# A change to a kernel

A Trainium2 kernel in raw Bass. Each change is traced through the code before it is run; then its result is given, and at the end why.

## The inputs

The reference program's inputs, by name, type and shape:

~~~text
L0_attn_hidden_states: float32 [4, 1024, 512]
L0_attn_Wq: float32 [512, 512]
L0_attn_Wk: float32 [512, 512]
L0_attn_Wv: float32 [512, 512]
L0_attn_Wo: float32 [512, 512]
L0_attn_bank_weights: float32 [16, 4]
L0_attn_memories: float32 [4, 16, 32, 32]
L0_attn_memory_norms: float32 [4, 16, 32]
L0_ffn_w_gate: float32 [512, 2048]
L0_ffn_w_up: float32 [512, 2048]
L0_ffn_w_down: float32 [2048, 512]
L0_c: float32 [4, 512]
L0_wmod: float32 [512, 3072]
~~~

## The kernel

This version passes the check below. Parts that the changes do not touch are left out, as marked.

~~~python
from contextlib import ExitStack
import concourse.bass as bass
from concourse import mybir
F32 = mybir.dt.float32
F32R = mybir.dt.float32r
BF16 = mybir.dt.bfloat16
ALU = mybir.AluOpType
ACT = mybir.ActivationFunctionType
AX_X = mybir.AxisListType.X
P = 128
D = 512
T = 512
S = T // P
SLOTS = 2
K = D // P
B = 4
NB = 4
DH = 32
HG = P // DH
J = 4
CH = 512
LN_EPS = 1e-5
NORM_EPS = 1e-6
X_RING = 3
SA, CA, GA, SB, CB, GB = range(6)
def adaln_kernel(nc, x, wqT, woT, bank_w, mem_hd, norm_hd, w_gate, w_up, w_down, cT, wmod, out):
    tokens = x.shape[0]
    NT = tokens // T
    TB = NT // B
# ... lines 30 to 33 left out
    x1_dram = nc.dram_tensor("x1_scratch", (tokens, D), F32, kind="Internal").ap()
    acc_dram = nc.dram_tensor("acc_scratch", (tokens, D), F32, kind="Internal").ap()
    h2_dram = nc.dram_tensor("h2T_scratch", (NT, P, K * T), F32, kind="Internal").ap()
    gate_dram = nc.dram_tensor("gates_scratch", (2, B, D), F32, kind="Internal").ap()
    def tiled(dram):
        return dram.rearrange("(t p s) d -> t p s d", p=P, s=S)
    x_t, x1_t, acc_t, out_t = tiled(x), tiled(x1_dram), tiled(acc_dram), tiled(out)
    with ExitStack() as ctx:
        def sem(name):
            return ctx.enter_context(nc.semaphore(name))
        bank = [ctx.enter_context(nc.psum_tensor(f"bank{i}", [P, 512], F32)) for i in range(8)]
        w_raw = ctx.enter_context(nc.sbuf_tensor("w_raw", [P, K * CH], F32))
        with ExitStack() as phase_a:
            def sba(name, shape, dt=F32):
                return phase_a.enter_context(nc.sbuf_tensor(name, shape, dt))
            wq_hi = sba("wq_hi", [P, K, D], F32R)
            wq_lo = sba("wq_lo", [P, K, D], F32R)
            h1_hi = sba("h1_hi", [P, K, T], F32R)
            h1_lo = sba("h1_lo", [P, K, T], F32R)
            xn1 = sba("xn1", [P, S, D])
            h1_full = sba("h1_full", [P, 2, T])
            exp_q = sba("exp_q", [P, 2, T])
            x_ring = sba("x_ring", [P, X_RING, S, D])
# ... lines 57 to 62 left out
            with ExitStack() as setup_only:
                wmod_sb = setup_only.enter_context(nc.sbuf_tensor("wmod_sb", [P, 2, K, D], F32))
            banks_r = [banks_r0, sba("banks_r1", [P, K, NB, P])]
# ... lines 66 to 68 left out
            attn_scaled = sba("attn_scaled", [P, D])
            wo_hi = sba("wo_hi", [P, K, D], F32R)
            wo_lo = sba("wo_lo", [P, K, D], F32R)
            ga_all = sba("ga_all", [P, B, D])
            mem_raw = sba("mem_raw", [P, K, NB, DH])
            xn2 = sba("xn2", [P, S, D])
            h2_full = sba("h2_full", [P, K, T])
            ident = sba("ident", [P, P])
            ones = sba("ones", [P, P])
            norm_raw = sba("norm_raw", [P, K, NB])
            norm_bd = sba("norm_bd", [P, K, NB, HG])
            bank_sb = sba("bank_sb", [P, K * HG, NB])
            bank_red = sba("bank_red", [P, K * HG])
            active_sum = sba("active_sum", [P, NB])
            bank_gate = sba("bank_gate", [P, K, NB, HG])
            inv_norm = sba("inv_norm", [P, 2, K * NB * HG])
            cT_sb = sba("cT_sb", [P, K, B])
# ... lines 86 to 91 stand in the diff
            ln_sd = sba("ln_sd", [P, 2, S])
            ln_rstd = sba("ln_rstd", [P, 2, S])
            ln_shift = sba("ln_shift", [P, 2, S])
        def sbb(name, shape, dt=F32):
            return ctx.enter_context(nc.sbuf_tensor(name, shape, dt))
        def in_halves(name, shape):
            return [sbb(f"{name}_hi", shape, F32R), sbb(f"{name}_lo", shape, F32R)]
        gate_w, up_w, down_w = [None] * SLOTS, [None] * SLOTS, [None] * SLOTS
        gate_w[0] = in_halves("gate_w0", [P, K, J, P])
        up_w[0] = in_halves("up_w0", [P, K, J, P])
        h2_raw = sbb("h2_raw", [P, K, T])
        h2_hi = sbb("h2_hi", [P, K, T], F32R)
        h2_lo = sbb("h2_lo", [P, K, T], F32R)
        over_x1 = sbb("over_x1", [P, 2, S, D])
# ... lines 106 to 108 left out
        pair_hi = sbb("pair_hi", [P, 2, T])
        pair_lo = sbb("pair_lo", [P, 2, T])
        first_wins = sbb("first_wins", [P, 2, T], BF16)
        both_of = sbb("both_of", [P, 2, T], BF16)
        one_each = sbb("one_each", [P, 1, T], BF16)
        keep = sbb("keep", [P, J, T], BF16)
        hs_hi = sbb("hs_hi", [P, J, T], F32R)
        hs_lo = sbb("hs_lo", [P, J, T], F32R)
        y = over_x1[:, 0]
        over_x1_rest = over_x1[:, 1]
        gb_row = over_x1_rest[:, 0]
        ffn_scaled = over_x1_rest[:, 1:3]
        gate_w[1] = in_halves("gate_w1", [P, K, J, P])
# ... lines 122 to 135 stand in the diff
        var_done, sd_done, rstd_done, shift_done = (
            [sem(f"{name}{i + 1}") for i in range(2)] for name in ("var_done", "sd_done", "rstd_done", "shift_done"))
        xn1_done, t1_done, h1_full_done, h1_hi_done, h1_lo_done = map(sem, (
            "xn1_done", "t1_done", "h1_full_done", "h1_hi_done", "h1_lo_done"))
        q_done, exp_done, neg_done, sigma_done, sigma_hi_done, sigma_lo_done = map(sem, (
            "q_done", "exp_done", "neg_done", "sigma_done", "sigma_hi_done", "sigma_lo_done"))
        norm_done, clip_done, recip_done, r_done = map(sem, ("norm_done", "clip_done", "recip_done", "r_done"))
        banks_done, banks_r_done, half_sum_done, comb_done = map(sem, (
            "banks_done", "banks_r_done", "half_sum_done", "comb_done"))
        combT_done, combT_hi_done, combT_lo_done = map(sem, ("combT_done", "combT_hi_done", "combT_lo_done"))
        wo_done, attn_scaled_done, x1_done = map(sem, ("wo_done", "attn_scaled_done", "x1_done"))
        xn2_done, t2_done, h2_full_done = map(sem, ("xn2_done", "t2_done", "h2_full_done"))
        w_in = [sem(f"w_in{i}") for i in range(3 * CHUNKS)]
        w_hi_done, w_lo_dve, w_lo_pool = map(sem, ("w_hi_done", "w_lo_dve", "w_lo_pool"))
        h2_in, h2_hi_done, h2_lo_done = map(sem, ("h2_in", "h2_hi_done", "h2_lo_done"))
        gate_done, up_done, silu_done, h_done, abs_done = map(sem, (
            "gate_done", "up_done", "silu_done", "h_done", "abs_done"))
        mask_step, kept_done, hs_hi_done, hs_lo_done, down_done = map(sem, (
            "mask_step", "kept_done", "hs_hi_done", "hs_lo_done", "down_done"))
        y_in, y_scaled, y_done, y_out = map(sem, ("y_in", "y_scaled", "y_done", "y_out"))
# ... lines 156 to 169 left out
        SPLITS = [(0, 0), (0, 1), (1, 0), (1, 1), (0, 2), (1, 2),
                  (2, 0), (2, 1), (3, 0), (3, 1), (2, 2), (3, 2)]
        RANK = {cm: i for i, cm in enumerate(SPLITS)}
        DVE_SPLITS = 4
        def w_lo_wait(eng, cm):
            if RANK[cm] < DVE_SPLITS:
                eng.wait_ge(w_lo_dve, RANK[cm] + 1)
            else:
                eng.wait_ge(w_lo_pool, RANK[cm] + 1 - DVE_SPLITS)
        def place(t):
            return (t + 1) % X_RING
        @block.sync
        def _(sp):
# ... lines 183 to 210 stand in the diff
            def store_h2(t):
                sp.wait_ge(h2_full_done, 4 * t + 4)
                sp.dma_start(h2_dram[t].rearrange("p (k n) -> p k n", k=K), h2_full[:]).then_inc(h2_out, 16)
            def load_w(cm):
                sp.dma_start(w_stage(*cm), w_dram(*cm)).then_inc(w_in[RANK[cm]], 16)
            for t in range(1, NT):
                if t == NT - 1:
                    sp.wait_ge(sigma_done, 4 * NT)
                    sp.wait_ge(x1_out, 16 * (t - 1))
                    sp.dma_start(h2_raw[:], h2_dram[0].rearrange("p (k n) -> p k n", k=K)).then_inc(h2_in, 16)
                store_x1(t - 1)
                if t + 2 < NT:
                    sp.wait_ge(xn2_done, 4 * t)
                    sp.wait_ge(x1_out, 16 * t)
                    sp.dma_start(x_ring[:, place(t + 2)], x_t[t + 2]).then_inc(x_in[place(t + 2)], 16)
# ... lines 226 to 279 left out
            load_y(acc_t, 0)
            with sp.Fori(NT + 1, NT2 - 1) as t:
                sp.wait_ge(h2_lo_done, 4 * t + 4)
                sp.dma_start(h2_raw[:], h2_dram[t - NT + 1].rearrange("p (k n) -> p k n", k=K)).then_inc(h2_in, 16)
                store_y(out_t, t - NT - 1, t - 1)
                load_y(acc_t, t - NT)
            t = NT2 - 1
            store_y(out_t, NT - 2, t - 1)
            load_y(acc_t, NT - 1)
            store_y(out_t, NT - 1, t)
        @block.gpsimd
        def _(pool):
            nc.gpsimd.memset(ident[:], 0.0).then_inc(ident_zero, 1)
# ... lines 293 to 300 stand in the diff
                    nc.gpsimd.tensor_tensor(sigma_lo[:, g], sigma[:, g], sigma_hi[:, g].bitcast(F32),
                                            ALU.subtract).then_inc(sigma_lo_done, 1)
            def h2_low(t2):
                for k in range(K):
                    pool.wait_ge(h2_hi_done, 4 * t2 + k + 1)
                    nc.gpsimd.tensor_tensor(h2_lo[:, k], h2_raw[:, k], h2_hi[:, k].bitcast(F32),
                                            ALU.subtract).then_inc(h2_lo_done, 1)
            def tile(t, first=False, last=False):
                for s in range(S):
                    u = 4 * t + s
                    r = banks_r[s % 2]
                    pool.wait_ge(banks_r_done, 4 * u + 4)
                    nc.gpsimd.tensor_tensor(r[:, :, 0:2], r[:, :, 0:2], r[:, :, 2:4],
                                            ALU.add).then_inc(half_sum_done, 1)
                    pool.wait_ge(half_sum_done, u + 1)
                    if not (first and s == 0):
                        pool.wait_ge(combT_done, u)
                    nc.gpsimd.tensor_tensor(combined[:], r[:, :, 0], r[:, :, 1],
                                            ALU.add).then_inc(comb_done, 1)
                    if last and s == 1:
                        h2_low(0)
# ... lines 322 to 327 stand in the diff
            tile(NT - 1, last=True)
            def split_w(cm):
                hi, lo, raw = w_split_views(*cm)
                pool.wait_ge(w_hi_done, RANK[cm] + 1)
                nc.gpsimd.tensor_tensor(lo[:], raw, hi[:].bitcast(F32), ALU.subtract).then_inc(w_lo_pool, 1)
            def hs_low(n):
                for j in range(J):
                    pool.wait_ge(hs_hi_done, 4 * n + j + 1)
                    nc.gpsimd.tensor_tensor(hs_lo[:, j], h_abs[:, j], hs_hi[:, j].bitcast(F32),
                                            ALU.subtract).then_inc(hs_lo_done, 1)
            def tile_b(t2, last=False):
                hs_low(2 * t2 - 1)
                hs_low(2 * t2)
# ... lines 341 to 367 left out
        def _(act):
            act.wait_ge(small_in, 16)
            nc.scalar.activation(silu_c[:], cT_sb[:], ACT.Silu).then_inc(silu_c_ready, 1)
            def normalize(t, which, dst, done):
                act.wait_ge(shift_done[which], t + 1)
                for s in range(S):
                    nc.scalar.activation(dst[:, s], x_ring[:, place(t), s], ACT.Identity,
                                         bias=ln_shift[:, which, s:s + 1],
                                         scale=ln_rstd[:, which, s:s + 1]).then_inc(done, 1)
            def ln_sqrt(t, which):
                act.wait_ge(var_done[which], t + 1)
                nc.scalar.activation(ln_sd[:, which], ln_var[:, which], ACT.Sqrt).then_inc(sd_done[which], 1)
            def h1_split(t, first=False):
                def full(k):
# ... lines 382 to 385 left out
                    nc.scalar.activation(h1_full[:, k % 2], bank[6 + k % 2][:], ACT.Identity,
                                         bias=mods[:, 0, k, bass.ds(b, 1)] if not first else mods[:, 0, k, 0:1],
                                         scale=mods[:, 1, k, bass.ds(b, 1)] if not first else mods[:, 1, k, 0:1]
                                         ).then_inc(h1_full_done, 1)
                def hi(k):
                    act.wait_ge(h1_full_done, 4 * t + k + 1)
                    nc.scalar.activation(h1_hi[:, k], h1_full[:, k % 2], ACT.Copy).then_inc(h1_hi_done, 1)
# ... lines 393 to 402 left out
            def h2_affine(t, first=False, blocks=range(K)):
                b = t // TB
                for k in blocks:
# ... lines 406 to 408 left out
                    nc.scalar.activation(h2_full[:, k], bank[6 + k % 2][:], ACT.Identity,
                                         bias=mods[:, 2, k, bass.ds(b, 1)],
                                         scale=mods[:, 3, k, bass.ds(b, 1)]).then_inc(h2_full_done, 1)
            def sigma_exp(t, g, first=False):
                act.wait_ge(q_done, 4 * t + g + 1)
                if not (first and g < 2):
                    act.wait_ge(sigma_done, 4 * t + g - 1)
                nc.scalar.activation(exp_q[:, g % 2], bank[g][:], ACT.Relu, scale=-1.0).then_inc(neg_done, 1)
                act.wait_ge(neg_done, 4 * t + g + 1)
                nc.scalar.activation(exp_q[:, g % 2], exp_q[:, g % 2], ACT.Exp, scale=-1.0).then_inc(exp_done, 1)
            def sigma_high(t, g):
                act.wait_ge(sigma_done, 4 * t + g + 1)
                nc.scalar.activation(sigma_hi[:, g], sigma[:, g], ACT.Copy).then_inc(sigma_hi_done, 1)
            def sigma_all(t, first=False, between=lambda: None):
                sigma_exp(t, 0, first)
                between()
                sigma_exp(t, 1, first)
                sigma_high(t, 0)
                sigma_exp(t, 2)
                sigma_high(t, 1)
                sigma_exp(t, 3)
                sigma_high(t, 2)
                sigma_high(t, 3)
            def combT_high(u, par, warm=True):
                act.wait_ge(combT_done, u + 1)
                if warm:
# ... lines 435 to 454 stand in the diff
                    def transposed():
                        if not (first and s == 0):
                            combT_high(u - 1, (s - 1) % 2, warm=not (first and s <= 2))
                    if s == 0:
                        transposed()
# ... lines 460 to 465 stand in the diff
                            ln_sqrt(t - 1, 1)
                    if s == 2:
                        if not last:
                            h1_split(t + 1)
                        transposed()
                        if not first:
                            normalize(t - 1, 1, xn2, xn2_done)
                    if s == 3:
                        if not first:
                            h2_affine(t - 1, blocks=(0, 1))
                        transposed()
                    if last and s == 0:
# ... lines 478 to 487 left out
                else:
                    sigma_all(t + 1, between=h2_rest)
            def split_w(cm):
                hi, _, raw = w_split_views(*cm)
                act.wait_ge(w_in[RANK[cm]], 16)
                nc.scalar.activation(hi[:], raw, ACT.Copy).then_inc(w_hi_done, 1)
            def h2_high(t2):
                act.wait_ge(h2_in, 16 * (t2 + 1))
                for k in range(K):
                    nc.scalar.activation(h2_hi[:, k], h2_raw[:, k], ACT.Copy).then_inc(h2_hi_done, 1)
            tile(0, first=True)
            act.wait_ge(wa_lo, 1)
            act.wait_ge(mods_ready, 2)
# ... lines 501 to 504 left out
            def hs_high(n, first=False):
                if not first:
                    act.wait_ge(down_done, 4 * n)
                for j in range(J):
                    act.wait_ge(kept_done, 4 * n + j + 1)
                    nc.scalar.activation(hs_hi[:, j], h_abs[:, j], ACT.Copy).then_inc(hs_hi_done, 1)
            def silu(n, j, first=False):
# ... lines 512 to 514 left out
                nc.scalar.activation(silu_g[:, j % 2], bank[2 * (j % 2)][:], ACT.Silu).then_inc(silu_done, 1)
            def absolute(n, cc, j, first=False):
# ... lines 517 to 519 left out
                nc.scalar.activation(h_abs[:, j], h_act[:, cc, j], ACT.Abs).then_inc(abs_done, 1)
# ... lines 521 to 539 left out
            ln_sqrt(last_tile, 1)
            silu(0, 1, first=True)
            normalize(last_tile, 1, xn2, xn2_done)
# ... lines 543 to 585 left out
        def _(dve):
            chain = [0]
            def link(ins):
                chain[0] += 1
                ins.then_inc(setup_dve, 1)
                dve.wait_ge(setup_dve, chain[0])
            def ln_stats(t, which, s, done):
                nc.vector.bn_stats(ln_raw[:, which, s], x_ring[:, place(t), s]).then_inc(done, 1)
# ... lines 594 to 597 left out
            def ln_variance(which):
                ins = nc.vector.tensor_scalar(ln_var[:, which], ln_mv[:, which, :, 1], LN_EPS, None, ALU.add)
                ins.then_inc(var_done[which], 1)
            def ln_scalars(t, which):
                dve.wait_ge(sd_done[which], t + 1)
                nc.vector.reciprocal(ln_rstd[:, which], ln_sd[:, which]).then_inc(rstd_done[which], 1)
                dve.wait_ge(rstd_done[which], t + 1)
                nc.vector.scalar_tensor_tensor(out=ln_shift[:, which], in0=ln_mv[:, which, :, 0], scalar=-1.0,
                                               in1=ln_rstd[:, which], op0=ALU.mult,
                                               op1=ALU.mult).then_inc(shift_done[which], 1)
            def h1_low(t, blocks=range(K)):
                for k in blocks:
                    dve.wait_ge(h1_hi_done, 4 * t + k + 1)
                    nc.vector.tensor_tensor(h1_lo[:, k], h1_full[:, k % 2], h1_hi[:, k].bitcast(F32),
                                            ALU.subtract).then_inc(h1_lo_done, 1)
            def sigma_of(t, g):
                dve.wait_ge(exp_done, 4 * t + g + 1)
                nc.vector.scalar_tensor_tensor(out=sigma[:, g], in0=bank[g][:], scalar=0.0, in1=exp_q[:, g % 2],
                                               op0=ALU.max, op1=ALU.add).then_inc(sigma_done, 1)
            nc.vector.memset(ones[:], 1.0).then_inc(consts_ready, 1)
            nc.vector.memset(xn2[:], 0.0)
            link(nc.vector.memset(norm_bd[:], 0.0))
            dve.wait_ge(x_in[place(0)], 16)
            for s in range(S):
                ln_stats(0, 0, s, bn1_done)
# ... lines 623 to 636 stand in the diff
                for k in range(K):
# ... lines 638 to 645 stand in the diff
            dve.wait_ge(bank_exp, 1)
            link(nc.vector.tensor_reduce(bank_red[:], bank_sb[:], AX_X, ALU.add))
            link(nc.vector.reciprocal(bank_red[:], bank_red[:]))
            link(nc.vector.tensor_tensor(bank_sb[:], bank_sb[:],
                                         bank_red[:].unsqueeze(2).broadcast_to([P, K * HG, NB]), ALU.mult))
            dve.wait_ge(active_mm, 1)
            link(nc.vector.tensor_reduce(active_sum[:],
                                         bank[5][:, 0:K * NB].rearrange("p (k n) -> p n k", k=K), AX_X, ALU.add))
            link(nc.vector.tensor_scalar(active_sum[:], active_sum[:], NORM_EPS, None, ALU.is_ge))
            for k in range(K):
                ins = nc.vector.tensor_tensor(bank_gate[:, k],
                                              bank_sb[:, HG * k:HG * k + HG].rearrange("p h n -> p n h"),
                                              active_sum[:].unsqueeze(2).broadcast_to([P, NB, HG]), ALU.mult)
            link(ins)
            dve.wait_ge(wa_hi, 2)
# ... lines 661 to 681 stand in the diff
                nc.vector.tensor_tensor(attn_scaled[:], bank[4][:], ga_all[:, b], ALU.mult
                                        ).then_inc(attn_scaled_done, 1)
                dve.wait_ge(attn_scaled_done, u + 1)
                xs = x_ring[:, place(tp), sp_]
                nc.vector.tensor_tensor(xs, xs, attn_scaled[:], ALU.add).then_inc(x1_done, 1)
                dve.wait_ge(x1_done, u + 1)
                ln_stats(tp, 1, sp_, bn2_done)
            def combT_low(u, par):
                dve.wait_ge(combT_hi_done, u + 1)
                nc.vector.tensor_tensor(combT_lo[par][:].rearrange("p k n -> p (k n)"), bank[5][:],
                                        combT_hi[par][:].rearrange("p k n -> p (k n)").bitcast(F32),
                                        ALU.subtract).then_inc(combT_lo_done, 1)
            def split_w_low(cm):
                hi, lo, raw = w_split_views(*cm)
                dve.wait_ge(w_hi_done, RANK[cm] + 1)
                nc.vector.tensor_tensor(lo[:], raw, hi[:].bitcast(F32), ALU.subtract).then_inc(w_lo_dve, 1)
            def scale_banks(u, s, first=False, between=lambda: None):
# ... lines 699 to 702 left out
                nc.vector.tensor_scalar(inv, bank[6][:, 0:K * NB * HG], NORM_EPS, None,
                                        ALU.max).then_inc(clip_done, 1)
                between()
                dve.wait_ge(clip_done, u + 1)
                nc.vector.reciprocal(inv, inv).then_inc(recip_done, 1)
                dve.wait_ge(recip_done, u + 1)
                nc.vector.tensor_tensor(inv, inv, bank_gate[:].rearrange("p k n h -> p (k n h)"),
                                        ALU.mult).then_inc(r_done, 1)
                dve.wait_ge(r_done, u + 1)
                for g in range(K):
                    dve.wait_ge(banks_done, 4 * u + g + 1)
                    r = inv[:, g * NB * HG:(g + 1) * NB * HG]
                    nc.vector.tensor_tensor(
                        banks_r[s % 2][:, g].rearrange("p n (h e) -> p (n h) e", h=HG),
                        bank[g][:].rearrange("p (a e) -> p a e", e=DH),
                        r.unsqueeze(2).broadcast_to([P, NB * HG, DH]), ALU.mult).then_inc(banks_r_done, 1)
            def tile(t, x_wait=None, first=False, last=False):
# ... lines 720 to 746 left out
                scale_banks(u, 0, first, between=lambda: None if last else ln_scalars(t + 1, 0))
# ... lines 748 to 753 left out
                    ln_aggregate(t - 1, 1, ag2_done)
                    ln_variance(1)
                if last:
                    split_w_low(SPLITS[0])
                scale_banks(u + 2, 0, first, between=lambda: None if first else ln_scalars(t - 1, 1))
                if not last:
                    h1_low(t + 1, (0, 1))
                if first:
                    dve.wait_ge(ga_in, 16 * B)
                attn_rest(t, 0, u)
                if not last:
                    h1_low(t + 1, (2, 3))
                combT_low(u + 1, 1)
# ... lines 767 to 772 stand in the diff
                    nxt = 2 + i
                    fills = r + (1 + nxt // X_RING)
                    tile(r * X_RING + (1 + i), lambda: dve.wait_ge(x_in[place(nxt)], fills * 16))
            tile(NT - 1, last=True)
            def hidden_act(n, cc, j):
                dve.wait_ge(silu_done, 4 * n + j + 1)
                dve.wait_ge(up_done, 4 * n + j + 1)
                nc.vector.tensor_tensor(h_act[:, cc, j], bank[2 * (j % 2) + 1][:], silu_g[:, j % 2],
                                        ALU.mult).then_inc(h_done, 1)
            MASK_STEPS = 10
            def sparsify(n, cc):
                def step(ins):
                    ins.then_inc(mask_step, 1)
# ... lines 786 to 791 left out
                step(nc.vector.tensor_tensor(first_wins[:], even, odd, ALU.is_ge))
                done(2)
                step(nc.vector.tensor_tensor(both_of[:, 0], pair_lo[:, 0], pair_hi[:, 1], ALU.is_ge))
# ... lines 795 to 798 left out
                step(nc.vector.tensor_tensor(first_wins[:], first_wins[:],
                                             one_each[:].broadcast_to([P, 2, T]), ALU.mult))
                done(7)
                step(nc.vector.tensor_tensor(keep[:, 0:J:2], both_of[:], first_wins[:], ALU.add))
# ... lines 803 to 805 left out
                for j in range(J):
                    nc.vector.tensor_tensor(h_abs[:, j], keep[:, j], h_act[:, cc, j],
                                            ALU.mult).then_inc(kept_done, 1)
            def add_ffn(t2):
                dve.wait_ge(y_in, 32 * (t2 + 1))
                for s in range(S):
                    dve.wait_ge(down_done, 4 * (2 * t2 + 1) + s + 1)
                    nc.vector.tensor_tensor(ffn_scaled[:, s % 2], bank[4 + s][:], gb_row,
                                            ALU.mult).then_inc(y_scaled, 1)
                    dve.wait_ge(y_scaled, 4 * t2 + s + 1)
                    nc.vector.tensor_tensor(y[:, s], y[:, s], ffn_scaled[:, s % 2], ALU.add).then_inc(y_done, 1)
# ... lines 817 to 833 left out
            ln_scalars(NT - 1, 1)
            hidden_act(0, 0, 1)
            split_w_low(SPLITS[2])
            hidden_act(0, 0, 2)
            split_w_low(SPLITS[3])
            hidden_act(0, 0, 3)
            tile_b(0, first=True)
            with dve.Fori(1, NT2) as t2:
                tile_b(t2)
            add_ffn(NT2 - 1)
        @block.tensor
        def _(pe):
            def mm3(out_, stat, mov, start, stop):
# ... lines 847 to 864 stand in the diff
                                              ident[:])
                ins.then_inc(done, 1)
            def t1(t, k):
                if k == 0:
                    pe.wait_ge(xn1_done, 4 * t + 4)
                if k >= 2:
                    pe.wait_ge(h1_full_done, 4 * t + k - 1)
                ln_transpose(xn1, t, k, t1_done)
            def t2(t, k):
                if k == 0:
                    pe.wait_ge(xn2_done, 4 * t + 4)
                if k >= 2:
                    pe.wait_ge(h2_full_done, 4 * t + k - 1)
                ln_transpose(xn2, t, k, t2_done)
            def q_block(t, g, first=False):
                if not first:
                    pe.wait_ge(banks_r_done, 4 * (4 * t - 1) + g + 1)
                for k in range(K):
                    if g == 0:
                        pe.wait_ge(h1_lo_done, 4 * t + k + 1)
                    ins = mm3(bank[g][:], (wq_hi[:, k, g * P:(g + 1) * P], wq_lo[:, k, g * P:(g + 1) * P]),
                              (h1_hi[:, k], h1_lo[:, k]), k == 0, k == K - 1)
                ins.then_inc(q_done, 1)
            def norms(u, s):
                for g in range(K):
                    cols = slice(g * NB * HG, (g + 1) * NB * HG)
                    ins = nc.tensor.matmul(bank[6][:, cols], sigma[:, g, s * P:(s + 1) * P],
                                           norm_bd[:, g].rearrange("p n h -> p (n h)"), start=True, stop=True)
                ins.then_inc(norm_done, 1)
            def banks_of(t, s):
                u = 4 * t + s
                for g in range(K):
# ... lines 897 to 900 left out
                    mm3(bank[g][:], (sigma_hi[:, g, s * P:(s + 1) * P], sigma_lo[:, g, s * P:(s + 1) * P]),
                        (mem_hi[:, g], mem_lo[:, g]), True, True).then_inc(banks_done, 1)
            def comb_transpose(u, first=False):
# ... lines 904 to 906 left out
                for g in range(K):
                    ins = nc.tensor.transpose(bank[5][:, g * P:(g + 1) * P], combined[:, g], ident[:])
                ins.then_inc(combT_done, 1)
            def wo_product(u, par, first=False):
# ... lines 911 to 913 left out
                for g in range(K):
                    ins = mm3(bank[4][:], (combT_hi[par][:, g], combT_lo[par][:, g]),
                              (wo_hi[:, g], wo_lo[:, g]), g == 0, g == K - 1)
                ins.then_inc(wo_done, 1)
            pe.wait_ge(ident_ready, 1)
            for k in range(K):
                if k == 1:
                    pe.wait_ge(mods_ready, 1)
                t1(0, k)
            pe.wait_ge(consts_ready, 1)
            pe.wait_ge(norm_in, 48)
            nc.tensor.matmul(bank[5][:, 0:K * NB], ones[:], norm_raw[:].rearrange("p k n -> p (k n)"),
                             start=True, stop=True).then_inc(active_mm, 1)
# ... lines 927 to 946 stand in the diff
                    wo_product(u - 2, 0)
                    comb_transpose(u - 1)
# ... lines 949 to 959 stand in the diff
                banks_of(t, 2)
# ... lines 961 to 967 stand in the diff
                    t1(t + 1, 3)
                comb_transpose(u + 1)
                if last:
                    pe.wait_ge(clip_done, u + 3)
                else:
                    pe.wait_ge(h1_full_done, 4 * (t + 1) + 3)
# ... lines 974 to 980 stand in the diff
                        pe.wait_ge(h1_full_done, 4 * (t + 1) + 4)
                    t2(t - 1, 1)
                comb_transpose(u + 2)
                if last:
                    pe.wait_ge(banks_r_done, 16 * NT)
# ... lines 986 to 992 stand in the diff
                    for g in range(1, K):
                        q_block(t + 1, g)
            def gate_or_up(t2, cc, chunk, j, m, first=False):
                n = 2 * t2 + cc
                hi, lo = (gate_w, up_w)[m][cc]
                if j == 0:
                    w_lo_wait(pe, (chunk, m))
                if not (first and j < 2):
                    pe.wait_ge((silu_done, h_done)[m], 4 * n + j - 1)
                for k in range(K):
                    if cc == 0 and j == 0 and m == 0:
                        pe.wait_ge(h2_lo_done, 4 * t2 + k + 1)
                    ins = mm3(bank[2 * (j % 2) + m][:], (hi[:, k, j], lo[:, k, j]),
                              (h2_hi[:, k], h2_lo[:, k]), k == 0, k == K - 1)
                ins.then_inc((gate_done, up_done)[m], 1)
# ... lines 1008 to 1015 left out
            def down(t2, cc, chunk, first=False):
# ... lines 1017 to 1023 left out
                for s in range(S):
                    for j in range(J):
# ... lines 1026 to 1028 left out
                        ins = mm3(bank[4 + s][:], (hs_hi[:, j, cols], hs_lo[:, j, cols]),
                                  (down_w[cc][0][:, j], down_w[cc][1][:, j]),
                                  cc == 0 and j == 0, cc == SLOTS - 1 and j == J - 1)
                    ins.then_inc(down_done, 1)
# ... lines 1033 to 1059 left out
_INS = ["x", "wqT", "woT", "bank_w", "mem_hd", "norm_hd", "w_gate", "w_up", "w_down", "cT", "wmod"]
def kernel(**inputs):
# ... lines 1062 to 1070 left out
    laid = {
        "x": x.reshape(b * s, d),
        "wqT": a["L0_attn_Wq"].T,
# ... lines 1074 to 1093 left out
~~~

## The check

Each version is built for the chip and then run in the instruction-level simulator with its race detector on. The run must end, and the outputs must be finite and agree with the reference within bounds. A version can fail by a data race, a semaphore race, a deadlock, NaN or inf, wrong values, a read of memory that it has not written, or a refusal by the build. The simulator fills memory that was never written with NaN and refuses most reads of bytes that still belong to an earlier tile.

## Change 1, to the kernel above

~~~diff
--- before.py
+++ after.py
@@ -86,6 +86,8 @@
             silu_c = sba("silu_c", [P, K, B])
             mods = sba("mods", [P, 4, K, B])
             gates = sba("gates", [B, 2, D])
+            gate_sign = sba("gate_sign", [B, 2, D])
+            mod_rows = sba("mod_rows", [B, 2, D])
             ln_raw = sba("ln_raw", [P, 2, S, 6])
             ln_mv = sba("ln_mv", [P, 2, S, 2])
             ln_var = sba("ln_var", [P, 2, S])
@@ -122,14 +124,15 @@
         up_w[1] = in_halves("up_w1", [P, K, J, P])
         down_w[0] = in_halves("down_w0", [P, J, D])
         down_w[1] = in_halves("down_w1", [P, J, D])
-        small_in, norm_in, wmod1_in, wmod2_in, wmod_gates_in, wq_in, wo_in = map(sem, (
-            "small_in", "norm_in", "wmod1_in", "wmod2_in", "wmod_gates_in", "wq_in", "wo_in"))
+        small_in, norm_in, wq_in, wo_in = map(sem, ("small_in", "norm_in", "wq_in", "wo_in"))
+        wmod_in = [sem(f"wmod_in{i}") for i in range(6)]
         x_in = [sem(f"x_in{i}") for i in range(X_RING)]
         gates_out, ga_in, x1_out, h2_out = map(sem, ("gates_out", "ga_in", "x1_out", "h2_out"))
         ident_zero, ident_ready, consts_ready, setup_dve = map(sem, (
             "ident_zero", "ident_ready", "consts_ready", "setup_dve"))
-        silu_c_ready, mods_mm, gates_mm, active_mm, mods_ready, gates_ready = map(sem, (
-            "silu_c_ready", "mods_mm", "gates_mm", "active_mm", "mods_ready", "gates_ready"))
+        silu_c_ready, mods_mm, rows_mm, rows_done, gates_mm, active_mm, mods_ready, gates_ready = map(sem, (
+            "silu_c_ready", "mods_mm", "rows_mm", "rows_done", "gates_mm", "active_mm", "mods_ready", "gates_ready"))
+        gate_abs_done = sem("gate_abs_done")
         bank_shifted, bank_exp, mem_bd_ready, wa_hi, wa_lo, gate_ready = map(sem, (
             "bank_shifted", "bank_exp", "mem_bd_ready", "wa_hi", "wa_lo", "gate_ready"))
         bn1_done, ag1_done, bn2_done, ag2_done = map(sem, ("bn1_done", "ag1_done", "bn2_done", "ag2_done"))
@@ -183,28 +186,32 @@
             with nc.allow_non_contiguous_dma(reason="16-byte rows of small tables"):
                 sp.dma_start(cT_sb[:], cT.rearrange("(k p) b -> p k b", p=P)).then_inc(small_in, 16)
                 wmod_k = wmod.rearrange("(k p) (i n) -> p i k n", p=P, n=D)
-                for i, block_ in enumerate((SA, CA)):
-                    sp.dma_start(wmod_sb[:, i], wmod_k[:, block_]).then_inc(wmod1_in, 16)
+                def load_mod(block_, place_):
+                    sp.dma_start(place_, wmod_k[:, block_]).then_inc(wmod_in[block_], 16)
+                load_mod(SA, wmod_sb[:, 0])
                 sp.dma_start(x_ring[:, place(0)], x_t[0]).then_inc(x_in[place(0)], 16)
-                sp.dma_start(banks_r[0][:].rearrange("p a b c -> p a (b c)"),
-                             wqT.rearrange("(k p) n -> p k n", p=P)).then_inc(wq_in, 16)
+                load_mod(CA, wmod_sb[:, 1])
                 sp.dma_start(norm_raw[:], norm_hd.rearrange("(k p) n -> p k n", p=P)).then_inc(norm_in, 16)
                 sp.dma_start(mem_raw[:], mem_hd.rearrange("(k p) n e -> p k n e", p=P)).then_inc(norm_in, 16)
                 sp.dma_start(bank_sb[:], bank_w.partition_broadcast(P)).then_inc(norm_in, 16)
-                for i, block_ in enumerate((GA, GB)):
-                    sp.dma_start(x_ring[:, place(2 - i)], wmod_k[:, block_]).then_inc(wmod_gates_in, 16)
+                sp.dma_start(banks_r[0][:].rearrange("p a b c -> p a (b c)"),
+                             wqT.rearrange("(k p) n -> p k n", p=P)).then_inc(wq_in, 16)
+                load_mod(GA, x_ring[:, place(2)])
                 sp.dma_start(h2_full[:], woT.rearrange("(k p) n -> p k n", p=P)).then_inc(wo_in, 16)
+                sp.dma_start(x_ring[:, place(1)], x_t[1]).then_inc(x_in[place(1)], 16)
                 sp.wait_ge(mods_mm, 1)
-                for i, block_ in enumerate((SB, CB)):
-                    sp.dma_start(wmod_sb[:, i], wmod_k[:, block_]).then_inc(wmod2_in, 16)
+                load_mod(GB, wmod_sb[:, 0])
+                sp.wait_ge(gate_ready, 1)
+                load_mod(SB, xn2[:])
                 sp.wait_ge(gates_mm, 2)
-                for t in (1, 2):
-                    sp.dma_start(x_ring[:, place(t)], x_t[t]).then_inc(x_in[place(t)], 16)
+                sp.dma_start(x_ring[:, place(2)], x_t[2]).then_inc(x_in[place(2)], 16)
             sp.wait_ge(gates_ready, 1)
             sp.dma_start(gate_dram.rearrange("g b d -> b g d"), gates[:]).then_inc(gates_out, 16)
             sp.wait_ge(gates_out, 16)
             for b in range(B):
                 sp.dma_start(ga_all[:, b], gate_dram[0, b].partition_broadcast(P)).then_inc(ga_in, 16)
+            sp.wait_ge(wa_lo, 1)
+            load_mod(CB, h2_full[:])
             def store_x1(t):
                 sp.wait_ge(x1_done, 4 * t + 4)
                 sp.dma_start(x1_t[t], x_ring[:, place(t)]).then_inc(x1_out, 16)
@@ -293,8 +300,6 @@
             pool.wait_ge(ident_zero, 1)
             nc.gpsimd.affine_select(out=ident[:], in_=ident[:], compare_op=ALU.not_equal, fill=1.0, base=0,
                                     pattern=[[-1, P]], channel_multiplier=1).then_inc(ident_ready, 1)
-            pool.wait_ge(wa_hi, 3)
-            nc.gpsimd.tensor_tensor(wo_lo[:], h2_full[:], wo_hi[:].bitcast(F32), ALU.subtract).then_inc(wa_lo, 1)
             def sigma_low(t):
                 for g in range(K):
                     pool.wait_ge(sigma_hi_done, 4 * t + g + 1)
@@ -322,6 +327,8 @@
                 if not last:
                     sigma_low(t + 1)
             sigma_low(0)
+            pool.wait_ge(wa_hi, 3)
+            nc.gpsimd.tensor_tensor(wo_lo[:], h2_full[:], wo_hi[:].bitcast(F32), ALU.subtract).then_inc(wa_lo, 1)
             tile(0, first=True)
             with pool.Fori(1, NT - 1) as t:
                 tile(t)
@@ -435,20 +442,26 @@
                     act.wait_ge(wo_done, u - 1)
                 nc.scalar.activation(combT_hi[par][:].rearrange("p k n -> p (k n)"), bank[5][:],
                                      ACT.Copy).then_inc(combT_hi_done, 1)
+            ln_sqrt(0, 0)
+            normalize(0, 0, xn1, xn1_done)
             act.wait_ge(wq_in, 16)
             nc.scalar.activation(wq_hi[:], banks_r[0][:].rearrange("p a b c -> p a (b c)"),
                                  ACT.Copy).then_inc(wa_hi, 1)
-            act.wait_ge(bank_shifted, 1)
-            nc.scalar.activation(bank_sb[:], bank_sb[:], ACT.Exp).then_inc(bank_exp, 1)
-            ln_sqrt(0, 0)
-            normalize(0, 0, xn1, xn1_done)
             act.wait_ge(mods_ready, 1)
             h1_split(0, first=True)
             act.wait_ge(mem_bd_ready, 1)
             nc.scalar.activation(mem_hi[:], xn2[:], ACT.Copy).then_inc(wa_hi, 1)
+            act.wait_ge(bank_shifted, 1)
+            nc.scalar.activation(bank_sb[:], bank_sb[:], ACT.Exp).then_inc(bank_exp, 1)
+            sigma_all(0, first=True)
             act.wait_ge(wo_in, 16)
             nc.scalar.activation(wo_hi[:], h2_full[:], ACT.Copy).then_inc(wa_hi, 1)
-            sigma_all(0, first=True)
+            for i in range(2):
+                act.wait_ge(gates_mm, i + 1)
+                nc.scalar.activation(gates[:, i], bank[4 + i][0:B, :], ACT.Abs, scale=2.0).then_inc(gate_abs_done, 1)
+            def copy_row(i):
+                act.wait_ge(rows_mm, i + 1)
+                nc.scalar.activation(mod_rows[:, i], bank[7][0:B, :], ACT.Copy).then_inc(rows_done, 1)
             def tile(t, first=False, last=False):
                 for s in range(S):
                     u = 4 * t + s
@@ -460,6 +473,8 @@
                         if not last:
                             ln_sqrt(t + 1, 0)
                             normalize(t + 1, 0, xn1, xn1_done)
+                    if first and s in (1, 3):
+                        copy_row(s // 2)
                     if s == 1:
                         transposed()
                         if not first:
@@ -623,14 +638,11 @@
             dve.wait_ge(bn1_done, 4)
             ln_aggregate(0, 0, ag1_done)
             ln_variance(0)
-            dve.wait_ge(wa_hi, 1)
-            nc.vector.tensor_tensor(wq_lo[:], banks_r[0][:].rearrange("p a b c -> p a (b c)"),
-                                    wq_hi[:].bitcast(F32), ALU.subtract)
+            ln_scalars(0, 0)
             dve.wait_ge(norm_in, 48)
             link(nc.vector.tensor_reduce(bank_red[:], bank_sb[:], AX_X, ALU.max))
             nc.vector.tensor_tensor(bank_sb[:], bank_sb[:], bank_red[:].unsqueeze(2).broadcast_to([P, K * HG, NB]),
                                     ALU.subtract).then_inc(bank_shifted, 1)
-            ln_scalars(0, 0)
             mem_bd = xn2[:].rearrange("p k (n h e) -> p k n h e", n=NB, h=HG)
             for hh in range(HG):
                 rows = slice(DH * hh, DH * hh + DH)
@@ -638,8 +650,11 @@
                     nc.vector.tensor_copy(mem_bd[rows, k, :, hh, :], mem_raw[rows, k])
                 ins = nc.vector.tensor_copy(norm_bd[rows, :, :, hh], norm_raw[rows])
             ins.then_inc(mem_bd_ready, 1)
+            dve.wait_ge(wa_hi, 1)
+            nc.vector.tensor_tensor(wq_lo[:], banks_r[0][:].rearrange("p a b c -> p a (b c)"),
+                                    wq_hi[:].bitcast(F32), ALU.subtract)
             dve.wait_ge(mods_mm, 1)
-            mm = bank[7][:, 0:4 * K * B].rearrange("p (i k b) -> p i k b", i=4, k=K)
+            mm, mm2 = (bank[i][:, 0:2 * K * B].rearrange("p (i k b) -> p i k b", i=2, k=K) for i in (7, 6))
             nc.vector.tensor_copy(mods[:, 0], mm[:, 0])
             nc.vector.tensor_scalar(mods[:, 1], mm[:, 1], 1.0, None, ALU.add).then_inc(mods_ready, 1)
             h1_low(0)
@@ -661,21 +676,15 @@
             nc.vector.tensor_tensor(mem_lo[:], xn2[:], mem_hi[:].bitcast(F32), ALU.subtract).then_inc(gate_ready, 1)
             for g in range(K):
                 sigma_of(0, g)
-            dve.wait_ge(mods_mm, 2)
-            nc.vector.tensor_copy(mods[:, 2], mm[:, 2])
-            nc.vector.tensor_scalar(mods[:, 3], mm[:, 3], 1.0, None, ALU.add).then_inc(mods_ready, 1)
-            dve.wait_ge(gates_mm, 2)
-            gate_abs = banks_r[0][0:B, 0:2].rearrange("b i n c -> b i (n c)")
             for i in range(2):
-                nc.vector.tensor_copy(gates[:, i], bank[3 + i][0:B, :]).then_inc(setup_dve, 1)
+                dve.wait_ge(gates_mm, i + 1)
+                nc.vector.tensor_scalar(gate_sign[:, i], bank[4 + i][0:B, :], 0.0, 0.5, ALU.is_ge,
+                                        ALU.subtract).then_inc(setup_dve, 1)
             chain[0] += 2
             dve.wait_ge(setup_dve, chain[0])
-            link(nc.vector.scalar_tensor_tensor(out=gate_abs, in0=gates[:], scalar=-1.0, in1=gates[:],
-                                                op0=ALU.mult, op1=ALU.max))
-            link(nc.vector.tensor_scalar(gate_abs, gate_abs, 0.25, None, ALU.max))
-            link(nc.vector.tensor_scalar(gates[:], gates[:], 0.0, 2.0, ALU.is_ge, ALU.mult))
-            nc.vector.scalar_tensor_tensor(out=gates[:], in0=gates[:], scalar=-1.0, in1=gate_abs,
-                                           op0=ALU.add, op1=ALU.mult).then_inc(gates_ready, 1)
+            dve.wait_ge(gate_abs_done, 2)
+            nc.vector.scalar_tensor_tensor(out=gates[:], in0=gates[:], scalar=0.5, in1=gate_sign[:],
+                                           op0=ALU.max, op1=ALU.mult).then_inc(gates_ready, 1)
             def attn_rest(tp, sp_, u):
                 dve.wait_ge(wo_done, u + 1)
                 b = tp // TB
@@ -767,6 +776,10 @@
                 scale_banks(u + 3, 1, first)
                 attn_rest(t, 1, u + 1)
                 combT_low(u + 2, 0)
+                if first:
+                    dve.wait_ge(mods_mm, 2)
+                    nc.vector.tensor_copy(mods[:, 2], mm2[:, 0])
+                    nc.vector.tensor_scalar(mods[:, 3], mm2[:, 1], 1.0, None, ALU.add).then_inc(mods_ready, 1)
             tile(0, lambda: dve.wait_ge(x_in[place(1)], 16), first=True)
             with dve.Fori(0, (NT - 2) // X_RING) as r:
                 for i in range(X_RING):
@@ -847,18 +860,22 @@
                 nc.tensor.matmul(out_, stat[0], mov[0], start=start, stop=False)
                 nc.tensor.matmul(out_, stat[0], mov[1], start=False, stop=False)
                 return nc.tensor.matmul(out_, stat[1], mov[0], start=False, stop=stop)
-            def mod_scalars(i, at_block):
+            def mod_scalars(i, block_):
+                pe.wait_ge(wmod_in[block_], 16)
                 for f in range(K):
                     for k in range(K):
                         at = (i * K + f) * B
-                        ins = nc.tensor.matmul(bank[7][:, at:at + B],
-                                               wmod_sb[:, at_block, k, f * P:(f + 1) * P], silu_c[:, k],
-                                               start=(k == 0), stop=(k == K - 1))
+                        ins = nc.tensor.matmul(bank[7][:, at:at + B], wmod_sb[:, i, k, f * P:(f + 1) * P],
+                                               silu_c[:, k], start=(k == 0), stop=(k == K - 1))
+                return ins
+            def mod_row(block_, staged, to):
+                pe.wait_ge(wmod_in[block_], 16)
+                for k in range(K):
+                    ins = nc.tensor.matmul(to[0:B, :], silu_c[:, k], staged[:, k], start=(k == 0), stop=(k == K - 1))
                 return ins
             pe.wait_ge(silu_c_ready, 1)
-            pe.wait_ge(wmod1_in, 32)
-            mod_scalars(0, 0)
-            mod_scalars(1, 1).then_inc(mods_mm, 1)
+            mod_scalars(0, SA)
+            mod_scalars(1, CA).then_inc(mods_mm, 1)
             def ln_transpose(src, t, k, done):
                 for s in range(S):
                     ins = nc.tensor.transpose(bank[6 + k % 2][:, s * P:(s + 1) * P], src[:, s, k * P:(k + 1) * P],
@@ -927,20 +944,9 @@
             pe.wait_ge(wa_hi, 1)
             for g in range(K):
                 q_block(0, g, first=True)
-            pe.wait_ge(sigma_done, 4)
-            pe.wait_ge(wmod2_in, 32)
-            mod_scalars(2, 0)
-            mod_scalars(3, 1).then_inc(mods_mm, 1)
-            pe.wait_ge(wmod_gates_in, 32)
-            for i, staged in enumerate((place(2), place(1))):
-                for k in range(K):
-                    ins = nc.tensor.matmul(bank[3 + i][0:B, :], silu_c[:, k], x_ring[:, staged, k],
-                                           start=(k == 0), stop=(k == K - 1))
-                ins.then_inc(gates_mm, 1)
-            pe.wait_ge(gates_ready, 1)
-            pe.wait_ge(mods_ready, 2)
+            mod_row(GA, x_ring[:, place(2)], bank[4]).then_inc(gates_mm, 1)
             pe.wait_ge(gate_ready, 1)
-            pe.wait_ge(wa_lo, 1)
+            mod_row(GB, wmod_sb[:, 0], bank[5]).then_inc(gates_mm, 1)
             def tile(t, first=False, last=False):
                 u = 4 * t
                 if not first:
@@ -949,11 +955,15 @@
                 pe.wait_ge(sigma_done, 4 * t + 4)
                 norms(u, 0)
                 banks_of(t, 0)
+                if first:
+                    mod_row(SB, xn2, bank[7]).then_inc(rows_mm, 1)
                 if not first:
                     wo_product(u - 1, 1)
                 pe.wait_ge(clip_done, u + 1)
                 norms(u + 1, 1)
                 banks_of(t, 1)
+                if first:
+                    pe.wait_ge(gates_ready, 1)
                 comb_transpose(u, first=first)
                 pe.wait_ge(clip_done, u + 2)
                 norms(u + 2, 2)
@@ -961,7 +971,11 @@
                 if not last:
                     pe.wait_ge(clip_done, u + 3)
                     t1(t + 1, 0)
+                    if first:
+                        pe.wait_ge(rows_done, 1)
                     t1(t + 1, 1)
+                if first:
+                    pe.wait_ge(wa_lo, 1)
                 wo_product(u, 0, first=first)
                 if not last:
                     t1(t + 1, 2)
@@ -974,7 +988,10 @@
                 norms(u + 3, 3)
                 banks_of(t, 3)
                 wo_product(u + 1, 1)
-                if not first:
+                if first:
+                    pe.wait_ge(h1_full_done, 8)
+                    mod_row(CB, h2_full, bank[7]).then_inc(rows_mm, 1)
+                else:
                     pe.wait_ge(clip_done, u + 4)
                     t2(t - 1, 0)
                     if not last:
@@ -986,7 +1003,16 @@
                     gate_or_up(0, 0, 0, 0, 0, first=True)
                 else:
                     q_block(t + 1, 0)
-                if not first:
+                if first:
+                    pe.wait_ge(rows_done, 2)
+                    pe.wait_ge(clip_done, 4)
+                    for i in range(2):
+                        for f in range(K):
+                            at = (i * K + f) * B
+                            ins = nc.tensor.transpose(bank[6][:, at:at + B], mod_rows[:, i, f * P:(f + 1) * P],
+                                                      ident[0:B, 0:B])
+                    ins.then_inc(mods_mm, 1)
+                else:
                     t2(t - 1, 2)
                     t2(t - 1, 3)
                 if not last:
~~~

### Trace

1. The hunks, in the diff's order.
- Allocations: `gate_sign` and `mod_rows`, each [B,2,D] F32, 4096 bytes per partition.
- Semaphores: six `wmod_in`, plus `rows_mm`, `rows_done`, `gate_abs_done`.
- sync: GA goes to x_ring slot 0, GB to `wmod_sb[:, 0]`, SB to `xn2`, CB to `h2_full`; x_t[1] and x_t[2] are split.
- gpsimd: `wo_lo` moves after `sigma_low(0)`.
- scalar: setup reordered, `Abs` of banks 4 and 5 into `gates`, `copy_row` from bank 7.
- vector: `ln_scalars(0,0)` and `wq_lo` move, new gate arithmetic, mods 2 and 3 come from bank 6 at the end of tile 0.
- tensor: `mod_row` into banks 4, 5, 7; transposes into bank 6; new waits.

2. Are the staging buffers free? `place(0)=1, place(1)=2, place(2)=0`. GA lands in slot 0, and x_t[2] overwrites it only after `sp.wait_ge(gates_mm, 2)`. x_t[1] enters slot 2, which nothing else uses now. GB overwrites `wmod_sb[:, 0]` after `mods_mm` 1, which follows every SA and CA matmul.

3. SB overwrites `xn2` after `gate_ready` 1. That increment is on `mem_lo`, which waited for `wa_hi` 2, the ScalarE read of `xn2`. Both readers are finished. The next writer is `normalize(0, 1, xn2, ...)` in tile 1, behind `copy_row(0)` and so behind `rows_mm` 1. CB overwrites `h2_full` after `wa_lo` 1; that pool instruction waited for `wa_hi` 3, so both wo readers are done.

4. Does `banks_r1`, which takes space released from `wmod_sb`, overwrite GB too early? DVE writes it in `scale_banks(1, 1)`, after its own wait `dve.wait_ge(gates_mm, i + 1)` with i=1. The PE read of GB precedes that.

5. Semaphore counts. `wa_hi`: wq=1, mem=2, wo=3, all from ScalarE in that order. `wq_lo` still comes before `h1_low(0)`, so `h1_lo_done` covers it for `q_block(0, g)`. Each `wmod_in[block_]` has one DMA and one threshold of 16. `setup_dve` gains two gate increments and `chain[0] += 2` matches.

6. Can setup stall? ScalarE: ln_sqrt, normalize, wq_hi, mods_ready, h1_split, mem_hi, bank Exp, sigma. DVE reaches `bank_shifted` and `mem_bd_ready` before its wait on `wa_hi` 1, then mods, h1_low, and only then `bank_exp`. That Exp needs only earlier DVE work. `sigma_all(0)` needs `sigma_done` from DVE after `mem_lo`, which needs the Exp and mem_hi already issued. No cycle appears.

7. Tile 0. PE: norms(0), banks_of(0,0), SB into bank 7, `rows_mm`=1. The old bank 7 contents (t1(0,3)) were consumed before sigma was computed. `t1(1, 1)` waits for `rows_done` 1; ScalarE gives it at s=1. CB into bank 7 waits for `h1_full_done` 8, the last read of t1(1,3). ScalarE issues `copy_row(1)` at s=3 after `h1_split(1)`, so 8 does not depend on row 2. SP's CB load needs gates_ready, ga stores and `wa_lo`, none behind `rows_mm` 2. This closes without a cycle.

8. The bank 6 transposes wait for `rows_done` 2 and `clip_done` 4. Columns `at` run 0..15 and 16..31; `mm2` reads exactly 32 columns as i,k,b. Operand [4,128] with a 4×4 identity gives [128,4]. Does norms(4,0) overwrite before DVE reads? PE waits `sigma_done` 8. q_block(1, g) needs `banks_r_done` 13 to 16, and after `scale_banks(u + 3, ...)` the printed DVE tile has only attn, combT and the mods copies, so sigma_of(1, ·) is later in DVE order. ScalarE consumes mods 2 and 3 after `act.wait_ge(mods_ready, 2)`.

9. Gate values: `gate_sign` is +0.5 or -0.5; `gates` holds |2x|. The result max(2|x|, 0.5)·(±0.5) is ±max(|x|, 0.25), equal to the old formula. At x=0 both give +0.25.

10. Banks 4 and 5. PE writes bank 4 (`gates_mm`=1), then, after `gate_ready` (past the `active_sum` read of bank 5), bank 5 (`gates_mm`=2). Later PE writes to both follow `pe.wait_ge(gates_ready, 1)`, and that instruction waited for `gate_abs_done` 2. PE against readers is ordered.

11. What about the readers against each other? ScalarE: `act.wait_ge(gates_mm, i + 1)` then `Abs` from `bank[4 + i][0:B, :]`. DVE: `dve.wait_ge(gates_mm, i + 1)` then `is_ge` from the same `bank[4 + i][0:B, :]`. Same bank, same partitions 0..3, two engines, one shared release. `dve.wait_ge(gate_abs_done, 2)` stands after both DVE reads, and ScalarE waits for nothing DVE does after `sigma_done` 4. For i=1, if GB's DMA is late, both engines are released by the same increment.

12. The Trainium skill's PSUM page says two engines in one bank and quadrant at once raise PSUM_COLLISION, reads against reads included, and that colliding reads return wrong data. Elsewhere the printed code keeps such pairs apart: `combT_low` waits `combT_hi_done` before reading bank 5, and `sigma_of` waits `exp_done` before reading `bank[g]`. Here no such wait exists. Whether the pair overlaps in time depends on the wo_hi copy and the GB load.

13. Space grows by 8 KiB in phase A. Several phase A allocations are in left-out lines, so the total cannot be formed; the visible ones plus plausible hidden ones come near the limit without evidently crossing it. The new operands are legal: PE writes PSUM, ScalarE and DVE read one PSUM input each, and pool touches only SBUF.

14. Weighing. Buffers, counts, values and the progress of tile 0 all close. One fault stays open: the unordered ScalarE and DVE reads of banks 4 and 5 in the same quadrant, a bank conflict under the hardware rule. The remaining doubt is whether the detector counts read against read; the space total is a smaller doubt. The forecast is a PSUM bank conflict at the gate reads.

Verdict before the run: it fails with a data race (chance of passing: 42 in 100).

### Result

The version failed with a data race.

~~~text
PsumBankConflict: PSUM bank conflict (core 0): Activation READ(bank4) and the earlier DVE READ(bank4) both use PSUM bank 4, partitions 0-31, and nothing orders them: the earlier instruction is DVE instruction #58 and engine Activation is only synchronized with DVE instructions through #57.
Prior Instruction I-1795 : DVE TensorScalarPtr wait:S[gates_mm]>=1 out=[dt.float32@gate_sign_set:[[1024, 4], [1, 512]]] in=[dt.float32@bank4_set:[[512, 4], [1, 512]], 0, 0.5] op0=AluOpType.is_ge reverse0=False op1=AluOpType.subtract reverse1=False apply_transpose=False is_tensor_scalar_addr=False is_scalar_tensor_tensor=False is_tensor_tensor_scan=False negate_second_output=False  update:S[setup_dve]++1
Current Instruction I-728 : ACT Activation wait:S[gates_mm]>=1 out=[dt.float32@gates_set:[[1024, 4], [1, 512]]] in=[dt.float32@bank4_set:[[512, 4], [1, 512]], 0, 2, 0] func=ActivationFunctionType.Abs  update:S[gate_abs_done]++1
~~~

## Why change 1 failed

Another version passed the same check. Against the failing version:

~~~diff
--- before.py
+++ after.py
@@ -132,7 +132,7 @@
             "ident_zero", "ident_ready", "consts_ready", "setup_dve"))
         silu_c_ready, mods_mm, rows_mm, rows_done, gates_mm, active_mm, mods_ready, gates_ready = map(sem, (
             "silu_c_ready", "mods_mm", "rows_mm", "rows_done", "gates_mm", "active_mm", "mods_ready", "gates_ready"))
-        gate_abs_done = sem("gate_abs_done")
+        gate_sign_done, gate_abs_done = map(sem, ("gate_sign_done", "gate_abs_done"))
         bank_shifted, bank_exp, mem_bd_ready, wa_hi, wa_lo, gate_ready = map(sem, (
             "bank_shifted", "bank_exp", "mem_bd_ready", "wa_hi", "wa_lo", "gate_ready"))
         bn1_done, ag1_done, bn2_done, ag2_done = map(sem, ("bn1_done", "ag1_done", "bn2_done", "ag2_done"))
@@ -457,7 +457,7 @@
             act.wait_ge(wo_in, 16)
             nc.scalar.activation(wo_hi[:], h2_full[:], ACT.Copy).then_inc(wa_hi, 1)
             for i in range(2):
-                act.wait_ge(gates_mm, i + 1)
+                act.wait_ge(gate_sign_done, i + 1)
                 nc.scalar.activation(gates[:, i], bank[4 + i][0:B, :], ACT.Abs, scale=2.0).then_inc(gate_abs_done, 1)
             def copy_row(i):
                 act.wait_ge(rows_mm, i + 1)
@@ -679,9 +679,8 @@
             for i in range(2):
                 dve.wait_ge(gates_mm, i + 1)
                 nc.vector.tensor_scalar(gate_sign[:, i], bank[4 + i][0:B, :], 0.0, 0.5, ALU.is_ge,
-                                        ALU.subtract).then_inc(setup_dve, 1)
-            chain[0] += 2
-            dve.wait_ge(setup_dve, chain[0])
+                                        ALU.subtract).then_inc(gate_sign_done, 1)
+            dve.wait_ge(gate_sign_done, 2)
             dve.wait_ge(gate_abs_done, 2)
             nc.vector.scalar_tensor_tensor(out=gates[:], in0=gates[:], scalar=0.5, in1=gate_sign[:],
                                            op0=ALU.max, op1=ALU.mult).then_inc(gates_ready, 1)
~~~

The change splits the gate arithmetic over two engines that read the same PSUM bank. ScalarE runs `act.wait_ge(gates_mm, i + 1)` and then `Abs` from `bank[4 + i][0:B, :]`; DVE runs `dve.wait_ge(gates_mm, i + 1)` and then the `is_ge` `tensor_scalar` from the same operand. One TensorE increment, `gates_mm` reaching 1, releases both. `dve.wait_ge(gate_abs_done, 2)` comes after both DVE reads, so it orders nothing before them. The message names exactly this pair on bank 4, partitions 0-31: DVE instruction #58, I-1795, and ScalarE I-728, synchronized with DVE only through #57.

The old code read each gate bank on DVE alone, with `tensor_copy(gates[:, i], bank[3 + i][0:B, :])`, and did the rest in SBUF.

The repair increments `gate_sign_done` on each DVE read and makes ScalarE wait for `gate_sign_done` at `i + 1`. The increment sits on the reading instruction, so the read is complete before `Abs` starts. That orders both banks and is a cure.

The message reports two reads of one bank and quadrant that nothing orders. The rule behind it is in the Trainium skill's PSUM page: two engines in one bank and quadrant at once raise `PSUM_COLLISION`, reads against reads included, and mostly return wrong data. On a chip the fault shows when the two reads overlap in time; no chip run is shown here.

The trace in hindsight. The forecast was right, and by the real cause. Step 11 decided it with the shared release on `gates_mm` and the late `gate_abs_done` wait; step 12 supplied the rule. One count in step 5 is misstated: `setup_dve` does not gain two gate increments, since the old `tensor_copy` loop made two as well, under the same `chain[0] += 2`. The change replaces those two and drops the three `link` increments that followed. The wait still matches, so nothing in the forecast rests on it. The growth of 8 KiB recounts as 2 × 2 × 512 × 4 = 8192 bytes per partition.

The result settles the doubt in step 14 about read against read: the checker counts it. It also shows that this version builds, so the space doubt of step 13, which rested on left-out allocations, is closed. The passing version keeps both new buffers and the moved loads of GB, SB and CB, so steps 2 to 8 are borne out in the simulator only, apart from the `setup_dve` count of step 5, which the repair replaces with `gate_sign_done`.

To carry over. When a change lets ScalarE and VectorE both read one matmul result in PSUM, look for a wait that orders the two reads against each other in that bank and quadrant; a shared wait on the TensorE semaphore does not.
